# A change to a kernel

A Trainium2 kernel in raw Bass. Each change is traced through the code before it is run; then its result is given, and at the end why.

## The inputs

From the reference program:

~~~python
kernel_name = 'mk_decoder_postln_d1_seqx_r4_8bd3c4'
~~~

The reference program's inputs, by name, type and shape:

~~~text
x: float32 [4, 512, 512]
fside_BxS2xS2_0: float32 [4, 512, 512]
ctx_1024: float32 [4, 512, 256]
L0_attn_q_a_w: float32 [384, 512]
L0_attn_q_a_ln_w: float32 [384]
L0_attn_q_b_w: float32 [3072, 384]
L0_attn_kv_a_w: float32 [192, 512]
L0_attn_kv_a_ln_w: float32 [128]
L0_attn_kv_b_w: float32 [4096, 128]
L0_attn_o_w: float32 [512, 2048]
L0_ffn_Wg: float32 [8, 512, 512]
L0_ffn_Wu: float32 [8, 512, 512]
L0_ffn_Wd: float32 [8, 512, 512]
L0_ffn_Wr: float32 [512, 8]
L0_ffn_temperature: float32 [1]
~~~

## The kernel

This version passes the check below. Parts that the changes do not touch are left out, as marked.

~~~python
from contextlib import ExitStack
import numpy as np
import concourse.bass as bass
from concourse import mybir
# ... lines 5 to 10 stand in the diff
P = 128
B, S, D = 4, 512, 512
H, NOPE, ROPE, VD = 16, 128, 64, 128
QL, KL = 384, 128
QB = S // P
NT = B * QB
KD = D // P
KQ = QL // P
NP = H // 2
E, FF = 8, 512
KF = FF // P
INNER = 256
RMS_EPS, LN_EPS, Q_EPS, QMAX = 1e-6, 1e-5, 1e-6, 127.0
SCALE = float(NOPE + ROPE) ** -0.5
MASKED = -1e30
ROUND = 1.5 * 2.0 ** 23
SWAP = [(i + 16) % 32 for i in range(32)]
SEEN = [(q + 1) * P for q in range(QB)]
def past(engine, semaphore, count):
    if not (isinstance(count, int) and count == 0):
        engine.wait_ge(semaphore, count)
class Chain:
    def __init__(self, engine, semaphore, base=0):
        self.engine, self.semaphore, self.base, self.n = engine, semaphore, base, 0
    def link(self, instruction):
        self.n += 1
        instruction.then_inc(self.semaphore, 1)
        self.engine.wait_ge(self.semaphore, self.base + self.n)
class Space:
    def __init__(self, nc, stack):
        self.nc, self.stack = nc, stack
    def sb(self, name, shape, dtype=F32):
        return self.stack.enter_context(self.nc.sbuf_tensor(name, shape, dtype))
    def psum(self, name, shape, dtype=F32):
        return self.stack.enter_context(self.nc.psum_tensor(name, shape, dtype))
    def sem(self, name):
        return self.stack.enter_context(self.nc.semaphore(name))
    def banks(self, name, n):
        return [self.psum(f"{name}{i}", [P, 512]) for i in range(n)]
def split_matmul(nc, out, w_hi, w_lo, x_hi, x_lo, start, stop):
    nc.tensor.matmul(out, w_hi, x_hi, start=start, stop=False)
    nc.tensor.matmul(out, w_hi, x_lo, start=False, stop=False)
    return nc.tensor.matmul(out, w_lo, x_hi, start=False, stop=stop)
def latent_phase(nc, g, io):
    with ExitStack() as stack:
# ... lines 56 to 72 left out
        nt = m.sb("newton", [P, QB, 2])
# ... lines 74 to 78 left out
        turned = m.banks("turned_bank", 3)
# ... lines 80 to 89 left out
        root_ready = m.sem("root_ready")
        normed = m.sem("normed")
# ... lines 92 to 100 left out
        dve_step = m.sem("lat_dve_step")
        block = stack.enter_context(nc.Block())
        @block.sync
        def _(sp):
            sp.dma_start(wa[:], io["w_a"].rearrange("(k p) n -> p k n", p=P)).then_inc(weights_in, 16)
            sp.dma_start(wr[:], io["w_kr"].rearrange("(k p) n -> p k n", p=P)).then_inc(weights_in, 16)
            xt_view = io["x_t"].rearrange("b (k p) n -> b p k n", p=P)
            sp.dma_start(x_t[:], xt_view[0]).then_inc(x_in, 16)
            for dst, name in ((g.ident, "ident"), (mask_in, "mask"), (g.cos, "cos"), (g.sin, "sin"), (g.ones, "ones")):
                sp.dma_start(dst[:], io[name]).then_inc(consts_in, 16)
            sp.dma_start(kv_gain[:], io["kv_ln"].partition_broadcast(P)).then_inc(consts_in, 16)
            sp.dma_start(g.q_gain[:], io["q_ln"]).then_inc(consts_in, 16)
            sp.dma_start(g.res[:], io["x"].rearrange("b (t p) n -> p (b t) n", p=P)).then_inc(consts_in, 16)
            with sp.Fori(1, B) as b:
                sp.wait_ge(x_split, b)
                sp.dma_start(x_t[:], xt_view[bass.ts(b, 1)].rearrange("b p k n -> (b p) k n")).then_inc(x_in, 16)
            sp.wait_ge(consts_in, 8 * 16)
        @block.scalar
        def _(act):
# ... lines 120 to 122 left out
            with act.Fori(0, B) as b:
# ... lines 124 to 133 left out
                for c in range(KQ + 1):
                    act.wait_ge(turn_mm, (KQ + 1) * b + c + 1)
                    bank = turned[c % 3]
                    dst = g.qn_hi[:, c, bass.ts(b, S)] if c < KQ else g.key_hi[:, bass.ts(b, S)]
# ... lines 138 to 141 left out
        def _(dve):
# ... lines 143 to 193 left out
        def _(pool):
            pool.wait_ge(consts_in, 8 * 16)
            with pool.Fori(0, B) as b:
                pool.wait_ge(rot_read, b + 1)
                nc.gpsimd.tensor_tensor(rot_swapped[:], rot_swapped[:], g.sin[:], ALU.mult).then_inc(pool_step, 1)
                pool.wait_ge(pool_step, b + 1)
                nc.gpsimd.tensor_tensor(rot[:], rot[:], rot_swapped[:], ALU.add).then_inc(rot_ready, 1)
# ... lines 201 to 224 left out
def attention_phase(nc, g, io):
    NS = 2 * B
    with ExitStack() as stack:
# ... lines 228 to 253 left out
        turned = m.banks("prob_bank", 2)
# ... lines 255 to 300 left out
        block = stack.enter_context(nc.Block())
# ... lines 302 to 480 left out
        def _(act):
# ... lines 482 to 492 left out
            def softmax(j, h, first_two):
                if not first_two:
                    act.wait_ge(turn_mm, 3 * (j - 1))
                for i, group in enumerate(GROUPS):
                    act.wait_ge(max_ready, NG * j + i + 1)
                    for q in group:
                        last = nc.scalar.activation(probs_at(h, q, 0, SEEN[q]), score_at(q), ACT.Exp,
                                                    bias=neg_max[:, h, q:q + 1], accum_out=row_sum[:, h, q:q + 1])
                    last.then_inc(exp_done, 1)
            def turn(j, parts):
# ... lines 503 to 537 left out
        def _(dve):
# ... lines 539 to 547 left out
            def front_one(kind, p, a, index):
                if kind == "wq":
                    dve.wait_ge(front_mm, index + 1)
                    src = front[:, 0:KQ * KL].rearrange("p (c n) -> p c n", c=KQ)
# ... lines 552 to 574 left out
            def normalise(j, h):
# ... lines 576 to 578 left out
                for q in range(QB):
                    row = probs_at(h, q, 0, SEEN[q])
                    last = nc.vector.tensor_scalar(row, row, row_inv[:, h, q:q + 1], None, ALU.mult)
                last.then_inc(probs_ready, 1)
            def turn(j, parts):
# ... lines 584 to 593 left out
            def add(n, b, tiles):
                for t in tiles:
                    bank = outp if t % 2 == 0 else mixed
                    row = g.res[:, b * QB + t, :]
# ... lines 598 to 643 left out
        def _(pool):
            def rope(n):
                pool.wait_ge(rope_read, n + 1)
                nc.gpsimd.tensor_tensor(rot_swapped[:], rot_swapped[:], g.sin[:], ALU.mult).then_inc(rope_swapped, 1)
                pool.wait_ge(rope_swapped, n + 1)
                nc.gpsimd.tensor_tensor(rot[:], rot[:], rot_swapped[:], ALU.add).then_inc(rope_turned, 1)
                pool.wait_ge(rope_hi, n + 1)
                nc.gpsimd.tensor_tensor(qr[64:P, 0, :], rot[0:64, :], qr[0:64, 0, :].bitcast(F32), ALU.subtract)
                nc.gpsimd.tensor_tensor(qr[0:64, 1, :], rot[64:P, :], qr[64:P, 1, :].bitcast(F32),
# ... lines 653 to 659 stand in the diff
    chain.link(last)
    nc.vector.memset(carry[:, 1:2], 0.0)
# ... lines 662 to 893 stand in the diff
        h_lo = m.sb("h_lo", [P, KF, S], F32R)
        silu = m.sb("silu", [P, S])
        h = m.sb("h", [P, S])
        wr = m.sb("router", [P, KD, E])
        wr_hi = m.sb("router_hi", [P, KD, E], F32R)
        wr_lo = m.sb("router_lo", [P, KD, E], F32R)
        temp = m.sb("temperature", [P, 1])
# ... lines 901 to 914 stand in the diff
        xturn_mm = m.sem("xturn_mm")
# ... lines 916 to 924 left out
        h_hi_ready = m.sem("h_hi_ready")
# ... lines 926 to 933 stand in the diff
        block = stack.enter_context(nc.Block())
        SPLITS = 2 * KF + 1
        def split_slices():
            for f in range(KF):
                for which in (0, 1):
                    yield which, slice(f * P, (f + 1) * P)
            yield 2, slice(0, D)
        @block.sync
        def _(sp):
# ... lines 943 to 950 stand in the diff
                    sp.dma_start(raw[i][:], views[i][bass.ts(e, 1)].rearrange("e p k n -> (e p) k n")).then_inc(w_in[i], 16)
                sp.wait_ge(w_ready, SPLITS * e)
                sp.dma_start(raw[2][:], views[2][bass.ts(e, 1)].rearrange("e p k n -> (e p) k n")).then_inc(w_in[2], 16)
            out = io["out"].rearrange("b (t p) n -> p (b t) n", p=P)
            for b in range(B):
                sp.wait_ge(normed, b + 1)
                sp.dma_start(out[:, b * QB:(b + 1) * QB, :], g.res[:, b * QB:(b + 1) * QB, :]).then_inc(out_done, 16)
            sp.wait_ge(out_done, 16 * B)
        @block.tensor
        def _(pe):
            for t in range(NT):
                bank = down[t % QB]
# ... lines 963 to 977 left out
            with pe.Fori(0, E) as e:
                for b in range(B):
                    turn = B * e + b
                    tokens = slice(b * S, (b + 1) * S)
                    for f in range(KF):
# ... lines 983 to 986 left out
                        for which, bank in ((0, gate[f % 2]), (1, up[f % 2])):
                            for k in range(KD):
                                cols = slice(f * P, (f + 1) * P)
# ... lines 990 to 1004 left out
        def _(act):
            for t in range(NT):
                act.wait_ge(xturn_mm, t + 1)
                nc.scalar.activation(x_hi[:, :, t * P:(t + 1) * P],
                                     down[t % QB][:].rearrange("p (k n) -> p k n", k=KD), ACT.Copy).then_inc(xturn_hi, 1)
            def split(e, after):
                for i, (which, cols) in enumerate(split_slices()):
                    if i < 2:
                        act.wait_ge(w_in[which], 16 * (e + 1))
                    elif which == 2:
                        act.wait_ge(w_in[2], 16 * (e + 1))
                    if after is not None:
                        if which == 2:
                            act.wait_ge(down_mm, B * QB * e)
                        elif which == 0:
                            act.wait_ge(gate_up_mm, B * KF * e - KF + i // 2 + 1)
                    nc.scalar.activation(w_hi[which][:, :, cols], raw[which][:, :, cols],
                                         ACT.Copy).then_inc(w_hi_ready, 1)
            def silus(e, b):
                for f in range(KF):
# ... lines 1025 to 1027 left out
                    nc.scalar.activation(silu[:], gate[f % 2][:], ACT.Silu).then_inc(silu_ready, 1)
                    act.wait_ge(h_ready, n + 3)
                    nc.scalar.activation(h_hi[:, f, :], h[:], ACT.Copy).then_inc(h_hi_ready, 1)
            split(0, None)
            act.wait_ge(logit_scaled, 1)
            nc.scalar.activation(r[1][:], r[0][:], ACT.Exp, scale=-1.0).then_inc(exp_ready, 1)
            act.wait_ge(near_ready, 1)
            nc.scalar.activation(r[1][:], r[0][:], ACT.Exp, scale=-1.0 / 0.1)
            nc.scalar.activation(r[2][:], r[0][:], ACT.Exp, scale=-1.0 / 0.3).then_inc(exp_ready, 1)
            with act.Fori(0, E - 1) as e:
                for b in range(B):
                    silus(e, b)
# ... lines 1040 to 1048 stand in the diff
            dve.wait_ge(router_in, 32)
            nc.vector.tensor_copy(wr_hi[:], wr[:]).then_inc(h_ready, 1)
            dve.wait_ge(h_ready, 1)
            nc.vector.tensor_tensor(wr_lo[:], wr[:], wr_hi[:].bitcast(F32), ALU.subtract).then_inc(h_ready, 1)
            chain.link(nc.vector.reciprocal(temp[:], temp[:]))
            for t in range(NT):
                dve.wait_ge(xturn_hi, t + 1)
# ... lines 1056 to 1067 stand in the diff
            dve.wait_ge(exp_ready, 1)
            chain.link(nc.vector.tensor_scalar(r[1][:], r[1][:], 1.0, None, ALU.add))
            chain.link(nc.vector.reciprocal(r[2][:], r[1][:]))
# ... lines 1071 to 1099 left out
            chain.link(nc.vector.tensor_tensor(fallback[:], fallback[:], none[:].unsqueeze(2).to_broadcast([P, NT, E]),
                                               ALU.mult))
            chain.link(nc.vector.tensor_scalar(none[:], none[:], -1.0, 1.0, ALU.mult, ALU.add))
            chain.link(nc.vector.tensor_tensor(weight[:], weight[:], none[:].unsqueeze(2).to_broadcast([P, NT, E]),
                                               ALU.mult))
# ... lines 1105 to 1111 stand in the diff
                        n = KF * turn + f
                        dve.wait_ge(silu_ready, n + 1)
                        nc.vector.tensor_tensor(h[:], up[f % 2][:], silu[:], ALU.mult).then_inc(h_ready, 1)
                        dve.wait_ge(h_hi_ready, n + 1)
                        nc.vector.tensor_tensor(h_lo[:, f, :], h[:], h_hi[:, f, :].bitcast(F32),
                                                ALU.subtract).then_inc(h_split, 1)
                        dve.wait_ge(h_split, n + 1)
                    for t in range(QB):
                        tile = b * QB + t
                        dve.wait_ge(down_mm, QB * turn + t + 1)
# ... lines 1122 to 1137 stand in the diff
        class g:
            res = m.sb("res", [P, NT, D])
            ident = m.sb("ident", [P, P])
# ... lines 1141 to 1147 stand in the diff
            g.sin = a.sb("sin", [P, S])
            g.q_gain = a.sb("q_gain", [P, KQ])
# ... lines 1150 to 1154 left out
            g.kr_lo = a.sb("kr_lo", [P, B * S], F32R)
            g.val_hi = a.sb("val_hi", [P, NT, KL], F32R)
# ... lines 1157 to 1162 stand in the diff
    half = ROPE // 2
    return np.concatenate([np.r_[q * 16:q * 16 + 16, half + q * 16:half + q * 16 + 16] for q in range(2)])
# ... lines 1165 to 1179 left out
def lay_out(inputs):
# ... lines 1181 to 1183 left out
    wq = a["L0_attn_q_b_w"].reshape(H, NOPE + ROPE, QL)
# ... lines 1185 to 1206 left out
def kernel(**inputs):
# ... lines 1208 to 1211 left out
    io = {k: nc.dram_tensor(f"in_{k}", v.shape, mybir.dt.from_np(v.dtype), kind="ExternalInput").ap()
          for k, v in arrays.items()}
    io["out"] = nc.dram_tensor("out_y", (B, S, D), F32, kind="ExternalOutput").ap()
# ... lines 1215 to 1217 left out
~~~

## The check

Each version is built for the chip and then run in the instruction-level simulator with its race detector on. The run must end, and the outputs must be finite and agree with the reference within bounds. A version can fail by a data race, a semaphore race, a deadlock, NaN or inf, wrong values, a read of memory that it has not written, or a refusal by the build. The simulator fills memory that was never written with NaN and refuses most reads of bytes that still belong to an earlier tile.

## Change 1, to the kernel above

~~~diff
--- before.py
+++ after.py
@@ -5,6 +5,7 @@
 F32 = mybir.dt.float32
 F32R = mybir.dt.float32r
 BF16 = mybir.dt.bfloat16
+I32 = mybir.dt.int32
 ALU = mybir.AluOpType
 ACT = mybir.ActivationFunctionType
 AX_X = mybir.AxisListType.X
@@ -653,7 +654,17 @@
                                         ALU.subtract).then_inc(rope_ready, 1)
             with pool.Fori(0, B * NP) as n:
                 rope(n)
-def norm_rows(nc, dve, chain, carry, rows, n, stats, mean_var, inv, newton, variance_ready, root_ready, count):
+def inverse_root(nc, chain, x, y, t):
+    xi, yi = x.bitcast(I32), y.bitcast(I32)
+    chain.link(nc.vector.tensor_scalar(yi, xi, 1, None, ALU.logical_shift_right))
+    chain.link(nc.vector.tensor_scalar(yi, yi, -1.0, float(0x5F3759DF), ALU.mult, ALU.add))
+    for _ in range(3):
+        chain.link(nc.vector.scalar_tensor_tensor(t, y, -0.5, y, ALU.mult, ALU.mult))
+        chain.link(nc.vector.tensor_tensor(t, t, x, ALU.mult))
+        chain.link(nc.vector.scalar_tensor_tensor(y, t, 1.5, y, ALU.add, ALU.mult))
+ROOT_LINKS = 11
+def norm_rows(nc, chain, space, rows, n):
+    stats, mean_var, inv, variance, t0, carry = space
     nc.vector.memset(carry[:, 0:1], 0.0)
     for t in range(n):
         last = nc.vector.bn_stats(stats[:, t, :], rows(t))
@@ -662,232 +673,269 @@
     for t in range(n):
         last = nc.vector.bn_aggr(mean_var[:, t, :], stats[:, t, :])
     chain.link(last)
-    chain.link(nc.vector.tensor_scalar(newton[:, 0:n], mean_var[:, 0:n, 1], LN_EPS, None, ALU.add))
-    dve.sem_inc(variance_ready, 1)
-    dve.wait_ge(root_ready, count)
-    chain.link(nc.vector.reciprocal(inv[:, 0:n], inv[:, 0:n]))
-    chain.link(nc.vector.tensor_tensor(newton[:, 0:n], newton[:, 0:n], inv[:, 0:n], ALU.mult))
-    chain.link(nc.vector.tensor_tensor(newton[:, 0:n], newton[:, 0:n], inv[:, 0:n], ALU.mult))
-    chain.link(nc.vector.tensor_scalar(newton[:, 0:n], newton[:, 0:n], -0.5, 1.5, ALU.mult, ALU.add))
-    chain.link(nc.vector.tensor_tensor(inv[:, 0:n], inv[:, 0:n], newton[:, 0:n], ALU.mult))
+    chain.link(nc.vector.tensor_scalar(variance[:], mean_var[:, :, 1], LN_EPS, None, ALU.add))
+    inverse_root(nc, chain, variance[:], inv[:], t0[:])
     for t in range(n):
         last = nc.vector.tensor_scalar(rows(t), rows(t), mean_var[:, t, 0:1], inv[:, t:t + 1],
                                        ALU.subtract, ALU.mult)
     return last
-NORM_STEPS = 8
+def norm_space(m, name):
+    return (m.sb(f"{name}_stats", [P, QB, 6]), m.sb(f"{name}_mean_var", [P, QB, 2]), m.sb(f"{name}_inv", [P, QB]),
+            m.sb(f"{name}_variance", [P, QB]), m.sb(f"{name}_t", [P, QB]), m.sb(f"{name}_carry", [P, 2]))
 def quant_phase(nc, g, io):
+    U = 2
     with ExitStack() as stack:
         m = Space(nc, stack)
-        w1 = m.sb("w1_rows", [P, KD, D])
-        w2 = m.sb("w2_rows", [P, KD, INNER])
-        xs = m.sb("xs", [P, QB, D])
-        ws = m.sb("ws", [P, KD, D])
-        hidden = m.sb("hidden", [P, QB, D])
-        gated = m.sb("gated", [P, QB, INNER])
-        amax = m.sb("amax", [P, 2, D])
-        top = m.sb("top", [P, 2, KD])
-        ratio = m.sb("ratio", [P, KD])
-        root = m.sb("root", [P, KD])
-        tiny = m.sb("tiny", [P, KD])
-        factor = m.sb("factor", [P, 2, KD])
-        diag = m.sb("diag", [P, 2, KD, P])
-        rowmax = m.sb("rowmax", [P, 2, KD])
-        step = m.sb("step", [P, 2, KD])
-        per = m.sb("per", [P, 2, KD])
-        xq = m.sb("xq", [P, QB, D], BF16)
-        wq = m.sb("wq", [P, KD, D], BF16)
-        xq_t = m.sb("xq_t", [P, KD, S], BF16)
-        wq_t = m.sb("wq_t", [P, KD, D], BF16)
-        wstep = m.sb("wstep", [P, D])
-        stats = m.sb("stats", [P, NT, 6])
-        mean_var = m.sb("mean_var", [P, NT, 2])
-        inv = m.sb("inv", [P, NT])
-        newton = m.sb("norm_newton", [P, NT])
-        round_bias = m.sb("round_bias", [P, 1])
-        top_bank = m.banks("top_bank", 2)
-        spread = m.banks("spread_bank", 2)
-        turned = [m.psum(f"qturn_bank{i}", [P, 1024], BF16) for i in range(2)]
-        out = m.psum("qout_bank", [P, 512])
-        step_bank = m.psum("step_bank", [P, 512])
-        w_in = m.sem("w_in")
-        amax_ready = m.sem("amax_ready")
-        top_mm = m.sem("top_mm")
-        ratio_ready = m.sem("ratio_ready")
-        qroot_ready = m.sem("qroot_ready")
-        diag_ready = m.sem("diag_ready")
-        spread_mm = m.sem("spread_mm")
-        scaled = m.sem("scaled")
-        rounded = m.sem("rounded")
-        quantised = m.sem("quantised")
-        qturn_mm = m.sem("qturn_mm")
-        qturn_read = m.sem("qturn_read")
-        step_mm = m.sem("step_mm")
-        step_read = m.sem("step_read")
-        qout_mm = m.sem("qout_mm")
-        qout_read = m.sem("qout_read")
-        silu_done = m.sem("silu_done")
-        batch_done = m.sem("batch_done")
-        variance_ready = m.sem("variance_ready")
-        nroot_ready = m.sem("nroot_ready")
+        both = range(U)
+        w1 = [m.sb(f"w1_rows{u}", [P, KD, D]) for u in both]
+        w2 = [m.sb(f"w2_rows{u}", [P, KD, INNER]) for u in both]
+        hidden = [m.sb(f"hidden{u}", [P, QB, D]) for u in both]
+        gated = [m.sb(f"gated{u}", [P, QB, INNER]) for u in both]
+        amax = [m.sb(f"amax{u}", [P, 2, D]) for u in both]
+        diag = [m.sb(f"diag{u}", [P, 2, KD, P]) for u in both]
+        rows = [m.sb(f"s_rows{u}", [P, 2, D]) for u in both]
+        quant = [m.sb(f"quantised{u}", [P, 2, QB, D], BF16) for u in both]
+        quant_t = [m.sb(f"quantised_t{u}", [P, 2, KD, D], BF16) for u in both]
+        wstep = [m.sb(f"w_scale_rows{u}", [P, D]) for u in both]
+        top = [m.sb(f"top{u}", [P, 2, KD]) for u in both]
+        ratio = [m.sb(f"ratio{u}", [P, KD]) for u in both]
+        root = [m.sb(f"root{u}", [P, KD]) for u in both]
+        tiny = [m.sb(f"tiny{u}", [P, KD]) for u in both]
+        factor = [m.sb(f"factor{u}", [P, 2, KD]) for u in both]
+        rowmax = [m.sb(f"rowmax{u}", [P, 2, KD]) for u in both]
+        step = [m.sb(f"step{u}", [P, 2, KD]) for u in both]
+        per = [m.sb(f"per{u}", [P, 2, KD]) for u in both]
+        norm = [norm_space(m, f"norm{u}") for u in both]
+        round_bias = m.sb("round_bias", [P, 2])
+        bank = [m.banks(f"quant_bank{u}_", 4) for u in both]
+        def sems(name):
+            return [m.sem(f"{name}{u}") for u in both]
+        w_in, amax_ready, top_mm, diag_ready = sems("qw_in"), sems("amax_ready"), sems("top_mm"), sems("diag_ready")
+        spread_mm, rows_copied, scaled, per_ready = sems("spread_mm"), sems("rows_copied"), sems("scaled"), sems("per_ready")
+        rounded, clamped, quantised = sems("rounded"), sems("clamped"), sems("quantised")
+        qturn_mm, qturn_read = sems("qturn_mm"), sems("qturn_read")
+        step_mm, step_read, qout_mm, qout_read = sems("step_mm"), sems("step_read"), sems("qout_mm"), sems("qout_read")
+        silu_done, gate_done, res_added, batch_done = sems("silu_done"), sems("gate_done"), sems("res_added"), sems("batch_done")
+        weights_used = sems("weights_used")
         dve_step = m.sem("quant_dve_step")
         block = stack.enter_context(nc.Block())
         LINEARS = ((0, w1, KD), (1, w2, INNER // P))
-        TURNS = 2 * sum(n for _, _, n in LINEARS)
+        ROUNDS = B // U
+        def halves(n):
+            return [range(c, min(c + 2, n)) for c in range(0, n, 2)]
+        READS = 2 * sum(len(halves(n)) for _, _, n in LINEARS)
+        def reads_before(i, side):
+            return 2 * len(halves(KD)) * i + side * len(halves(LINEARS[i][2]))
         @block.sync
         def _(sp):
-            def load(b):
-                for w, name in ((w1, "w_gate_up"), (w2, "w_down")):
-                    view = io[name].rearrange("b (t p) n -> b p t n", p=P)[bass.ts(b, 1)]
-                    sp.dma_start(w[:], view.rearrange("b p t n -> (b p) t n")).then_inc(w_in, 16)
+            def load(c):
+                for u in both:
+                    for w, name in ((w1, "w_gate_up"), (w2, "w_down")):
+                        view = io[name].rearrange("b (t p) n -> b p t n", p=P)[bass.ds(c * U + u, 1)]
+                        sp.dma_start(w[u][:], view.rearrange("b p t n -> (b p) t n")).then_inc(w_in[u], 16)
             load(0)
-            with sp.Fori(1, B) as b:
-                sp.wait_ge(batch_done, b)
-                load(b)
+            for i, name in enumerate(("w_g", "w_u", "w_d")):
+                sp.dma_start(g.raw[i][:], io[name][0].rearrange("(k p) n -> p k n", p=P)).then_inc(g.expert_in[i], 16)
+            with sp.Fori(1, ROUNDS) as c:
+                for u in both:
+                    sp.wait_ge(batch_done[u], c)
+                load(c)
         @block.scalar
         def _(act):
-            act.wait_ge(variance_ready, 1)
-            nc.scalar.activation(inv[:], newton[:], ACT.Sqrt).then_inc(nroot_ready, 1)
-            with act.Fori(0, B) as b:
+            with act.Fori(0, ROUNDS) as c:
                 for i, w, n in LINEARS:
-                    act.wait_ge(ratio_ready, 2 * b + i + 1)
-                    nc.scalar.activation(root[:, 0:n], ratio[:, 0:n], ACT.Sqrt).then_inc(qroot_ready, 1)
-                    for side, data in ((0, xs), (1, ws)):
-                        act.wait_ge(scaled, 4 * b + 2 * i + side + 1)
-                        for t in range(QB):
-                            row = data[:, t, 0:n * P]
-                            last = nc.scalar.activation(row, row, ACT.Identity, bias=round_bias[:],
-                                                        scale=per[:, side, t:t + 1])
-                        last.then_inc(rounded, 1)
-                    act.wait_ge(step_mm, 2 * b + i + 1)
-                    nc.scalar.activation(wstep[:], step_bank[:], ACT.Copy).then_inc(step_read, 1)
-                    for c in range(n):
-                        act.wait_ge(qturn_mm, TURNS * b + (0, 2 * KD)[i] + c + 1)
-                        nc.scalar.activation(xq_t[:, c, :], turned[0][:, 0:S], ACT.Copy).then_inc(qturn_read, 1)
+                    width = n * P
+                    for u in both:
+                        for side in range(2):
+                            act.wait_ge(spread_mm[u], 2 * (2 * c + i) + side + 1)
+                            nc.scalar.activation(rows[u][:, side, 0:width], bank[u][2 + side][:, 0:width],
+                                                 ACT.Copy).then_inc(rows_copied[u], 1)
+                    for side in range(2):
+                        for u in both:
+                            data = hidden[u] if side == 0 else w[u]
+                            act.wait_ge(per_ready[u], 2 * (2 * c + i) + side + 1)
+                            for t in range(QB):
+                                row = data[:, t, 0:width]
+                                last = nc.scalar.activation(row, row, ACT.Identity, bias=round_bias[:, 0:1],
+                                                            scale=per[u][:, side, t:t + 1])
+                            last.then_inc(rounded[u], 1)
+                        for u in both:
+                            data = hidden[u] if side == 0 else w[u]
+                            act.wait_ge(clamped[u], 2 * (2 * c + i) + side + 1)
+                            nc.scalar.activation(quant[u][:, side, :, 0:width], data[:, :, 0:width], ACT.Identity,
+                                                 bias=round_bias[:, 1:2]).then_inc(quantised[u], 1)
+                        for u in both:
+                            for h, tiles in enumerate(halves(n)):
+                                act.wait_ge(qturn_mm[u], READS * c + reads_before(i, side) + h + 1)
+                                src = bank[u][2 * side + h][:].bitcast(BF16).rearrange("p (k n) -> p k n", k=2)
+                                nc.scalar.activation(quant_t[u][:, side, tiles[0]:tiles[-1] + 1, :],
+                                                     src[:, 0:len(tiles), :], ACT.Copy).then_inc(qturn_read[u], 1)
+                    for u in both:
+                        act.wait_ge(step_mm[u], 2 * c + i + 1)
+                        nc.scalar.activation(wstep[u][:], bank[u][0][:], ACT.Copy).then_inc(step_read[u], 1)
                     if i == 0:
-                        for t in range(QB):
-                            act.wait_ge(qout_read, 2 * QB * b + t + 1)
-                            nc.scalar.activation(gated[:, t, :], hidden[:, t, 0:INNER], ACT.Silu).then_inc(silu_done, 1)
-                act.wait_ge(variance_ready, b + 2)
-                nc.scalar.activation(inv[:, 0:QB], newton[:, 0:QB], ACT.Sqrt).then_inc(nroot_ready, 1)
+                        for u in both:
+                            act.wait_ge(qout_read[u], 2 * QB * c + QB)
+                            nc.scalar.activation(gated[u][:], hidden[u][:, :, 0:INNER], ACT.Silu).then_inc(silu_done[u], 1)
         @block.vector
         def _(dve):
             start = Chain(dve, dve_step)
-            start.link(nc.vector.memset(round_bias[:], ROUND))
-            last = norm_rows(nc, dve, start, g.carry, lambda t: g.res[:, t, :], NT, stats, mean_var, inv, newton,
-                             variance_ready, nroot_ready, 1)
-            start.link(last)
-            BATCH = 46
-            with dve.Fori(0, B) as b:
-                chain = Chain(dve, dve_step, start.n + b * BATCH)
-                res = g.res[:, bass.ts(b, QB), :]
+            nc.vector.memset(round_bias[:, 0:1], ROUND)
+            start.link(nc.vector.memset(round_bias[:, 1:2], -ROUND))
+            LINKS = U * (2 * (3 + ROOT_LINKS) + 2 * (2 + ROOT_LINKS + 4) + 4 * 3 + 2)
+            with dve.Fori(0, ROUNDS) as c:
+                chain = Chain(dve, dve_step, start.n + c * LINKS)
+                def tile(u, t, n=1):
+                    return g.res[:, bass.ds((c * U + u) * QB + t, n), :]
+                for u in both:
+                    chain.link(norm_rows(nc, chain, norm[u], lambda t: tile(u, t), QB))
                 for i, w, n in LINEARS:
-                    x = res if i == 0 else gated[:]
                     width = n * P
-                    dve.wait_ge(w_in, 32 * (b + 1))
-                    for side, data in ((0, x), (1, w[:])):
-                        nc.vector.tensor_reduce(amax[:, side, 0:width], data.rearrange("p t k -> p k t"), AX_X,
-                                                ALU.max, apply_absolute_value=True).then_inc(amax_ready, 1)
-                    dve.wait_ge(top_mm, 2 * (2 * b + i) + 2)
+                    def source(u, side):
+                        return w[u][:] if side else tile(u, 0, QB) if i == 0 else gated[u][:]
+                    for side in (1, 0):
+                        for u in both:
+                            if side:
+                                dve.wait_ge(w_in[u], 32 * (c + 1))
+                            elif i == 1:
+                                dve.wait_ge(gate_done[u], c + 1)
+                            nc.vector.tensor_reduce(amax[u][:, side, 0:width],
+                                                    source(u, side).rearrange("p t k -> p k t"), AX_X, ALU.max,
+                                                    apply_absolute_value=True).then_inc(amax_ready[u], 1)
+                    for u in both:
+                        dve.wait_ge(top_mm[u], 2 * (2 * c + i) + 2)
+                        for side in range(2):
+                            last = nc.vector.tensor_reduce(
+                                top[u][:, side, 0:n], bank[u][side][:, 0:width].rearrange("p (k q) -> p k q", k=n),
+                                AX_X, ALU.max)
+                        chain.link(last)
+                        chain.link(nc.vector.tensor_scalar(top[u][:, :, 0:n], top[u][:, :, 0:n], Q_EPS, None, ALU.max))
+                        chain.link(nc.vector.reciprocal(tiny[u][:, 0:n], top[u][:, 1, 0:n]))
+                        chain.link(nc.vector.tensor_tensor(ratio[u][:, 0:n], top[u][:, 0, 0:n], tiny[u][:, 0:n], ALU.mult))
+                        inverse_root(nc, chain, ratio[u][:, 0:n], root[u][:, 0:n], tiny[u][:, 0:n])
+                        chain.link(nc.vector.tensor_tensor(tiny[u][:, 0:n], ratio[u][:, 0:n], root[u][:, 0:n], ALU.mult))
+                        chain.link(nc.vector.tensor_scalar(factor[u][:, 1, 0:n], tiny[u][:, 0:n], Q_EPS, None, ALU.max))
+                        nc.vector.reciprocal(factor[u][:, 0, 0:n], factor[u][:, 1, 0:n]).then_inc(scaled[u], 1)
+                        dve.wait_ge(scaled[u], 3 * (2 * c + i) + 1)
+                        for side in range(2):
+                            for k in range(n):
+                                last = nc.vector.tensor_scalar(diag[u][:, side, k, :], g.ident[:],
+                                                               factor[u][:, side, k:k + 1], None, ALU.mult)
+                            last.then_inc(diag_ready[u], 1)
                     for side in range(2):
-                        last = nc.vector.tensor_reduce(
-                            top[:, side, 0:n], top_bank[side][:, 0:width].rearrange("p (k q) -> p k q", k=n),
-                            AX_X, ALU.max)
-                    chain.link(last)
-                    chain.link(nc.vector.tensor_scalar(top[:, :, 0:n], top[:, :, 0:n], Q_EPS, None, ALU.max))
-                    chain.link(nc.vector.reciprocal(tiny[:, 0:n], top[:, 1, 0:n]))
-                    nc.vector.tensor_tensor(ratio[:, 0:n], top[:, 0, 0:n], tiny[:, 0:n],
-                                            ALU.mult).then_inc(ratio_ready, 1)
-                    dve.wait_ge(qroot_ready, 2 * b + i + 1)
-                    chain.link(nc.vector.reciprocal(tiny[:, 0:n], root[:, 0:n]))
-                    chain.link(nc.vector.tensor_tensor(tiny[:, 0:n], tiny[:, 0:n], ratio[:, 0:n], ALU.mult))
-                    chain.link(nc.vector.tensor_tensor(tiny[:, 0:n], tiny[:, 0:n], root[:, 0:n], ALU.add))
-                    chain.link(nc.vector.tensor_scalar(factor[:, 1, 0:n], tiny[:, 0:n], 0.5, Q_EPS, ALU.mult, ALU.max))
-                    chain.link(nc.vector.reciprocal(factor[:, 0, 0:n], factor[:, 1, 0:n]))
-                    for side in range(2):
-                        for k in range(n):
-                            last = nc.vector.tensor_scalar(diag[:, side, k, :], g.ident[:],
-                                                           factor[:, side, k:k + 1], None, ALU.mult)
-                        last.then_inc(diag_ready, 1)
-                    for side, data, dst in ((0, x, xs), (1, w[:], ws)):
-                        dve.wait_ge(spread_mm, 2 * (2 * b + i) + side + 1)
-                        for t in range(QB):
-                            last = nc.vector.tensor_tensor(dst[:, t, 0:width], data[:, t, :],
-                                                           spread[side][:, 0:width], ALU.mult)
-                        chain.link(last)
-                        chain.link(nc.vector.tensor_reduce(rowmax[:, side, :], dst[:, :, 0:width], AX_X, ALU.max,
-                                                           apply_absolute_value=True))
-                        chain.link(nc.vector.tensor_scalar(rowmax[:, side, :], rowmax[:, side, :], Q_EPS, None, ALU.max))
-                        chain.link(nc.vector.tensor_scalar(step[:, side, :], rowmax[:, side, :], 1.0 / QMAX, None,
-                                                           ALU.mult))
-                        nc.vector.reciprocal(per[:, side, :], step[:, side, :]).then_inc(scaled, 1)
-                    dve.wait_ge(spread_mm, 2 * (2 * b + i) + 2)
-                    for t in range(KD):
-                        last = nc.vector.tensor_scalar(diag[:, 0, t, :], g.ident[:], step[:, 1, t:t + 1], None, ALU.mult)
-                    last.then_inc(diag_ready, 1)
-                    for side, data, dst in ((0, xs, xq), (1, ws, wq)):
-                        dve.wait_ge(rounded, 4 * b + 2 * i + side + 1)
-                        v = data[:, :, 0:width]
-                        chain.link(nc.vector.tensor_scalar(v, v, ROUND - QMAX, ROUND + QMAX, ALU.max, ALU.min))
-                        nc.vector.tensor_scalar(dst[:, :, 0:width], v, -ROUND, None, ALU.add).then_inc(quantised, 1)
-                    for c in range(n):
-                        dve.wait_ge(qturn_mm, TURNS * b + (0, 2 * KD)[i] + n + c + 1)
-                        nc.vector.tensor_copy(wq_t[:, c, :], turned[1][:, 0:D]).then_inc(qturn_read, 1)
-                    dve.wait_ge(step_read, 2 * b + i + 1)
+                        for u in both:
+                            if side == 0:
+                                dve.wait_ge(rows_copied[u], 2 * (2 * c + i) + 1)
+                                row = rows[u][:, 0, 0:width]
+                                last = nc.vector.tensor_tensor(
+                                    hidden[u][:, :, 0:width], source(u, 0),
+                                    row.unsqueeze(1).to_broadcast([P, QB, width]), ALU.mult)
+                                last.then_inc(scaled[u], 1)
+                                dve.wait_ge(scaled[u], 3 * (2 * c + i) + 2)
+                            else:
+                                dve.wait_ge(scaled[u], 3 * (2 * c + i) + 3)
+                            data = hidden[u] if side == 0 else w[u]
+                            chain.link(nc.vector.tensor_reduce(rowmax[u][:, side, :], data[:, :, 0:width], AX_X, ALU.max,
+                                                               apply_absolute_value=True))
+                            chain.link(nc.vector.tensor_scalar(step[u][:, side, :], rowmax[u][:, side, :], Q_EPS,
+                                                               1.0 / QMAX, ALU.max, ALU.mult))
+                            nc.vector.reciprocal(per[u][:, side, :], step[u][:, side, :]).then_inc(per_ready[u], 1)
+                        for u in both:
+                            data = (hidden[u] if side == 0 else w[u])[:, :, 0:width]
+                            dve.wait_ge(rounded[u], 2 * (2 * c + i) + side + 1)
+                            nc.vector.tensor_scalar(data, data, ROUND - QMAX, ROUND + QMAX, ALU.max,
+                                                    ALU.min).then_inc(clamped[u], 1)
+                    for u in both:
+                        dve.wait_ge(clamped[u], 2 * (2 * c + i) + 2)
+                        for t in range(KD):
+                            last = nc.vector.tensor_scalar(diag[u][:, 0, t, :], g.ident[:], step[u][:, 1, t:t + 1],
+                                                           None, ALU.mult)
+                        last.then_inc(diag_ready[u], 1)
                     for t in range(QB):
-                        dve.wait_ge(qout_mm, 2 * QB * b + QB * i + t + 1)
-                        nc.vector.scalar_tensor_tensor(hidden[:, t, :], out[:], step[:, 0, t:t + 1], wstep[:],
-                                                       ALU.mult, ALU.mult).then_inc(qout_read, 1)
-                    dve.wait_ge(qout_read, 2 * QB * b + QB * (i + 1))
-                    if i == 0:
-                        dve.wait_ge(silu_done, QB * (b + 1))
-                        chain.link(nc.vector.tensor_tensor(gated[:], gated[:], hidden[:, :, INNER:], ALU.mult))
-                    else:
-                        chain.link(nc.vector.tensor_tensor(res, res, hidden[:], ALU.add))
-                last = norm_rows(nc, dve, chain, g.carry, lambda t: g.res[:, bass.ds(b * QB + t, 1), :], QB, stats, mean_var,
-                                 inv, newton, variance_ready, nroot_ready, b + 2)
-                last.then_inc(batch_done, 1)
-                assert chain.n == BATCH, chain.n
+                        for u in both:
+                            if t == 0:
+                                dve.wait_ge(step_read[u], 2 * c + i + 1)
+                            dve.wait_ge(qout_mm[u], 2 * QB * c + QB * i + t + 1)
+                            nc.vector.scalar_tensor_tensor(hidden[u][:, t, :], bank[u][1 + t % 3][:],
+                                                           step[u][:, 0, t:t + 1], wstep[u][:], ALU.mult,
+                                                           ALU.mult).then_inc(qout_read[u], 1)
+                for u in both:
+                    dve.wait_ge(res_added[u], c + 1)
+                    last = norm_rows(nc, chain, norm[u], lambda t: tile(u, t), QB)
+                    last.then_inc(batch_done[u], 1)
+                for u in both:
+                    dve.wait_ge(batch_done[u], c + 1)
+                print("links", chain.n, LINKS)
+        @block.gpsimd
+        def _(pool):
+            with pool.Fori(0, ROUNDS) as c:
+                for i, w, n in LINEARS:
+                    width = n * P
+                    for u in both:
+                        pool.wait_ge(rows_copied[u], 2 * (2 * c + i) + 2)
+                        pool.wait_ge(scaled[u], 3 * (2 * c + i) + 2)
+                        for t in range(KD):
+                            last = nc.gpsimd.tensor_tensor(w[u][:, t, :], w[u][:, t, :], rows[u][:, 1, 0:width], ALU.mult)
+                        last.then_inc(scaled[u], 1)
+                    for u in both:
+                        if i == 0:
+                            pool.wait_ge(silu_done[u], c + 1)
+                            nc.gpsimd.tensor_tensor(gated[u][:], gated[u][:], hidden[u][:, :, INNER:],
+                                                    ALU.mult).then_inc(gate_done[u], 1)
+                        else:
+                            for t in range(QB):
+                                pool.wait_ge(qout_read[u], 2 * QB * c + QB + t + 1)
+                                row = g.res[:, bass.ds((c * U + u) * QB + t, 1), :]
+                                last = nc.gpsimd.tensor_tensor(row, row, hidden[u][:, t:t + 1, :], ALU.add)
+                            last.then_inc(res_added[u], 1)
         @block.tensor
         def _(pe):
-            with pe.Fori(0, B) as b:
+            with pe.Fori(0, ROUNDS) as c:
                 for i, w, n in LINEARS:
                     width = n * P
+                    for u in both:
+                        pe.wait_ge(amax_ready[u], 2 * (2 * c + i) + 2)
+                        for side in range(2):
+                            for k in range(n):
+                                last = nc.tensor.transpose(bank[u][side][:, k * P:(k + 1) * P],
+                                                           amax[u][:, side, k * P:(k + 1) * P], g.ident[:])
+                            last.then_inc(top_mm[u], 1)
+                    for u in both:
+                        for side in range(2):
+                            pe.wait_ge(diag_ready[u], 3 * (2 * c + i) + side + 1)
+                            nc.tensor.matmul(bank[u][2 + side][:, 0:width], g.ones[:], diag[u][:, side, 0:n, :],
+                                             start=True, stop=True).then_inc(spread_mm[u], 1)
                     for side in range(2):
-                        pe.wait_ge(amax_ready, 2 * (2 * b + i) + side + 1)
-                        for k in range(n):
-                            last = nc.tensor.transpose(top_bank[side][:, k * P:(k + 1) * P],
-                                                       amax[:, side, k * P:(k + 1) * P], g.ident[:])
-                        last.then_inc(top_mm, 1)
-                    for side in range(2):
-                        pe.wait_ge(diag_ready, 3 * (2 * b + i) + side + 1)
-                        nc.tensor.matmul(spread[side][:, 0:width], g.ones[:], diag[:, side, 0:n, :],
-                                         start=True, stop=True).then_inc(spread_mm, 1)
-                    pe.wait_ge(diag_ready, 3 * (2 * b + i) + 3)
-                    nc.tensor.matmul(step_bank[:], g.ones[:], diag[:, 0, :, :], start=True, stop=True).then_inc(step_mm, 1)
-                    for side, data in ((0, xq), (1, wq)):
-                        pe.wait_ge(quantised, 2 * (2 * b + i) + side + 1)
-                        for c in range(n):
-                            if (i, side, c) != (0, 0, 0):
-                                pe.wait_ge(qturn_read, TURNS * b + (0, 2 * KD)[i] + side * n + c)
-                            for t in range(QB):
-                                last = nc.tensor.transpose(turned[side][:, t * P:(t + 1) * P],
-                                                           data[:, t, c * P:(c + 1) * P], g.ident_b[:])
-                            last.then_inc(qturn_mm, 1)
-                    pe.wait_ge(qturn_read, TURNS * b + (0, 2 * KD)[i] + 2 * n)
+                        for u in both:
+                            pe.wait_ge(quantised[u], 2 * (2 * c + i) + side + 1)
+                            for h, tiles in enumerate(halves(n)):
+                                out = bank[u][2 * side + h][:].bitcast(BF16)
+                                for k in tiles:
+                                    for t in range(QB):
+                                        at = (k % 2) * D + t * P
+                                        last = nc.tensor.transpose(out[:, at:at + P],
+                                                                   quant[u][:, side, t, k * P:(k + 1) * P], g.ident_b[:])
+                                last.then_inc(qturn_mm[u], 1)
+                    for u in both:
+                        pe.wait_ge(diag_ready[u], 3 * (2 * c + i) + 3)
+                        pe.wait_ge(qturn_read[u], READS * c + reads_before(i, 1) + len(halves(n)))
+                        nc.tensor.matmul(bank[u][0][:], g.ones[:], diag[u][:, 0, :, :], start=True,
+                                         stop=True).then_inc(step_mm[u], 1)
                     for t in range(QB):
-                        if (i, t) != (0, 0):
-                            pe.wait_ge(qout_read, 2 * QB * b + QB * i + t)
-                        for c in range(n):
-                            last = nc.tensor.matmul(out[:], xq_t[:, c, t * P:(t + 1) * P], wq_t[:, c, :],
-                                                    start=c == 0, stop=c == n - 1)
-                        last.then_inc(qout_mm, 1)
+                        for u in both:
+                            if t == 3:
+                                pe.wait_ge(qout_read[u], 2 * QB * c + QB * i + 1)
+                            for k in range(n):
+                                last = nc.tensor.matmul(bank[u][1 + t % 3][:], quant_t[u][:, 0, k, t * P:(t + 1) * P],
+                                                        quant_t[u][:, 1, k, :], start=k == 0, stop=k == n - 1)
+                            last.then_inc(qout_mm[u], 1)
 def expert_phase(nc, g, io):
     lower, upper, centre = 0.5 - float(np.log(4.0 / 3.0)), 0.5, 1.0 / float(np.e)
     with ExitStack() as stack:
         m = Space(nc, stack)
         x_hi = m.sb("xt_hi", [P, KD, NT * P], F32R)
         x_lo = m.sb("xt_lo", [P, KD, NT * P], F32R)
-        raw = [m.sb(f"raw_{k}", [P, KD, FF]) for k in ("gate", "up", "down")]
+        raw = g.raw
         w_hi = [m.sb(f"hi_{k}", [P, KD, FF], F32R) for k in ("gate", "up", "down")]
         w_lo = [m.sb(f"lo_{k}", [P, KD, FF], F32R) for k in ("gate", "up", "down")]
         h_hi = m.sb("h_hi", [P, KF, S], F32R)
@@ -901,14 +949,11 @@
         weight = m.sb("weight", [P, NT, E])
         r = [m.sb(f"route{i}", [P, NT, E]) for i in range(5)]
         rs = [m.sb(f"route_sum{i}", [P, NT]) for i in range(3)]
-        stats = m.sb("stats2", [P, NT, 6])
-        mean_var = m.sb("mean_var2", [P, NT, 2])
-        inv = m.sb("inv2", [P, NT])
-        newton = m.sb("norm_newton2", [P, NT])
+        norm = norm_space(m, "norm_out")
         gate = m.banks("gate_bank", 2)
         up = m.banks("up_bank", 2)
         down = m.banks("down_bank", QB)
-        w_in = [m.sem(f"{k}_in") for k in ("gate", "up", "down")]
+        w_in = g.expert_in
         router_in = m.sem("router_in")
         w_hi_ready = m.sem("w_hi_ready")
         w_ready = m.sem("w_ready")
@@ -926,8 +971,6 @@
         h_split = m.sem("h_split")
         down_mm = m.sem("down_mm")
         down_added = m.sem("down_added")
-        variance_ready = m.sem("variance2_ready")
-        root_ready = m.sem("root2_ready")
         normed = m.sem("normed2")
         out_done = m.sem("out_done")
         dve_step = m.sem("expert_dve_step")
@@ -943,8 +986,6 @@
             views = [io[k].rearrange("e (k p) n -> e p k n", p=P) for k in ("w_g", "w_u", "w_d")]
             sp.dma_start(wr[:], io["w_router"].rearrange("(k p) e -> p k e", p=P)).then_inc(router_in, 16)
             sp.dma_start(temp[:], io["temperature"].partition_broadcast(P)).then_inc(router_in, 16)
-            for i in range(3):
-                sp.dma_start(raw[i][:], views[i][0]).then_inc(w_in[i], 16)
             with sp.Fori(1, E) as e:
                 sp.wait_ge(w_ready, SPLITS * e - 1)
                 for i in range(2):
@@ -1040,9 +1081,6 @@
                 split(e + 1, True)
             for b in range(B):
                 silus(E - 1, b)
-            for b in range(B):
-                act.wait_ge(variance_ready, b + 1)
-                nc.scalar.activation(inv[:, 0:QB], newton[:, 0:QB], ACT.Sqrt).then_inc(root_ready, 1)
         @block.vector
         def _(dve):
             chain = Chain(dve, dve_step)
@@ -1056,12 +1094,6 @@
                 tile = slice(t * P, (t + 1) * P)
                 nc.vector.tensor_tensor(x_lo[:, :, tile], down[t % QB][:].rearrange("p (k n) -> p k n", k=KD),
                                         x_hi[:, :, tile].bitcast(F32), ALU.subtract).then_inc(xturn_lo, 1)
-            def split(e):
-                for i, (which, cols) in enumerate(split_slices()):
-                    dve.wait_ge(w_hi_ready, SPLITS * e + i + 1)
-                    nc.vector.tensor_tensor(w_lo[which][:, :, cols], raw[which][:, :, cols],
-                                            w_hi[which][:, :, cols].bitcast(F32), ALU.subtract).then_inc(w_ready, 1)
-            split(0)
             dve.wait_ge(logit_mm, 1)
             nc.vector.tensor_scalar(r[0][:], gate[0][:, 0:NT * E].rearrange("p (t e) -> p t e", e=E), temp[:, 0:1],
                                     None, ALU.mult).then_inc(logit_scaled, 1)
@@ -1105,7 +1137,7 @@
             chain.link(nc.vector.tensor_tensor(weight[:], weight[:], fallback[:], ALU.add))
             chain.link(nc.vector.tensor_reduce(rs[0][:], weight[:], AX_X, ALU.add))
             row_scale(weight, rs[0])
-            def batches(e):
+            def batches(e, last_expert):
                 for b in range(B):
                     turn = B * e + b
                     for f in range(KF):
@@ -1122,16 +1154,25 @@
                         row = g.res[:, tile, :]
                         nc.vector.scalar_tensor_tensor(row, down[t][:], weight[:, tile, bass.ds(e, 1)], row,
                                                        ALU.mult, ALU.add).then_inc(down_added, 1)
+                    if last_expert:
+                        dve.wait_ge(down_added, QB * (turn + 1))
+                        last = norm_rows(nc, chain, norm, lambda t: g.res[:, b * QB + t, :], QB)
+                        last.then_inc(normed, 1)
+                        dve.wait_ge(normed, b + 1)
             with dve.Fori(0, E - 1) as e:
-                batches(e)
-                split(e + 1)
-            batches(E - 1)
-            dve.wait_ge(down_added, QB * B * E)
-            for b in range(B):
-                last = norm_rows(nc, dve, chain, g.carry, lambda t: g.res[:, b * QB + t, :], QB, stats, mean_var, inv, newton,
-                                 variance_ready, root_ready, b + 1)
-                chain.link(last)
-                dve.sem_inc(normed, 1)
+                batches(e, False)
+            batches(E - 1, True)
+        @block.gpsimd
+        def _(pool):
+            def split(e):
+                for i, (which, cols) in enumerate(split_slices()):
+                    for k in range(KD):
+                        pool.wait_ge(w_hi_ready, SPLITS * e + i + 1)
+                        last = nc.gpsimd.tensor_tensor(w_lo[which][:, k, cols], raw[which][:, k, cols],
+                                                       w_hi[which][:, k, cols].bitcast(F32), ALU.subtract)
+                    last.then_inc(w_ready, 1)
+            with pool.Fori(0, E) as e:
+                split(e)
 def build(nc, io):
     with ExitStack() as stack:
         m = Space(nc, stack)
@@ -1141,7 +1182,6 @@
             ident_b = m.sb("ident_b", [P, P], BF16)
             mask = m.sb("mask", [P, P], BF16)
             ones = m.sb("ones", [P, P])
-            carry = m.sb("carry", [P, 2])
         with ExitStack() as inner:
             a = Space(nc, inner)
             g.cos = a.sb("cos", [P, S])
@@ -1157,6 +1197,8 @@
             g.val_lo = a.sb("val_lo", [P, NT, KL], F32R)
             latent_phase(nc, g, io)
             attention_phase(nc, g, io)
+        g.raw = [m.sb(f"raw_{k}", [P, KD, FF]) for k in ("gate", "up", "down")]
+        g.expert_in = [m.sem(f"{k}_in") for k in ("gate", "up", "down")]
         quant_phase(nc, g, io)
         expert_phase(nc, g, io)
 def rotary_order():
~~~

### Trace

1. The hunks, in order.
- `I32` is added.
- `inverse_root` and `ROOT_LINKS = 11` are added. `norm_rows` loses `variance_ready`/`root_ready` and takes `space`.
- `norm_space` replaces `NORM_STEPS`.
- `quant_phase` is rewritten for U = 2 batches per round and ROUNDS = 2. It has paired buffers, four PSUM banks per u, paired semaphores, one `dve_step`, a new `LINKS`, and a Pool program.
- `expert_phase` takes `raw` and `w_in` from `g`. Its norm runs per batch, and the weight split moves from Vector to Pool.
- `build` drops `carry` and adds `g.raw` and `g.expert_in`.

2. `inverse_root`: are there 11 links? Two links set the seed and three trips link three each, so 2 + 9 = 11, matching `ROOT_LINKS`. Each operand is linked before its next reader. `x`, `y` and `t` are distinct buffers in both callers: variance/inv/t0 and ratio/root/tiny.

3. `norm_rows`: it links after `bn_stats`, after `bn_aggr` and after the variance add, which is 3, plus 11 from the root. That is 14 per call. The returned `last` is not linked inside. `variance[:]` is [P, 4], filled from `mean_var[:, :, 1]` with n = QB = 4, so every column is written.

4. Quant memory. Per partition, w1 takes 16 KiB, w2 8, hidden 16, gated 8, amax 8, diag 8, rows 8, quant 16, quant_t 16 and wstep 4, for 108 KiB. `g.res` at 32 and `g.raw` at 24 give 164 KiB plus small tiles. The Trainium skill's SBUF page gives about 208 KiB usable, so it fits. The expert phase holds the same `raw` bytes as before. PSUM is 2 × 4 = 8 banks, all of them.

5. Quant PSUM reuse, c = 0, i = 0, one u. Transposes of amax fill banks 0 and 1, and spread fills 2 and 3 after `diag_ready`. Vector reads 0 and 1 before it makes the diag. ACT copies 2 and 3 into `rows`. Side-0 turns then overwrite 0 and 1, after `quantised` 1, which lies behind Vector's reads. Side-1 turns overwrite 2 and 3, after `quantised` 2, behind ACT's copies. The step matmul takes bank 0 after `qturn_read` reaches 4 (`reads_before(0, 1)` = 2, plus 2). Output tiles use banks 1, 2, 3, 1, and t = 3 waits `qout_read` ≥ 1. For i = 1, amax transposes need `amax_ready` 4, which Vector produces after its earlier reads. No bank is left open here.

6. Quant SBUF reuse. Is `diag[u][:, 0]` rewritten while the side-0 spread still reads it? Vector has passed `rows_copied` 1, which ACT posts after `spread_mm` 1. Is `hidden` overwritten by the i = 1 product while Pool reads it for the gate? The side-0 amax waits `gate_done` ≥ c + 1, earlier on Vector. Is `w` scaled by Pool while Vector reduces it? Pool waits `scaled` 2, which follows the reduction. ACT's rounding of `w` follows `per_ready` 2, behind `scaled` 3.

7. `scaled` receives from two engines: Vector posts 1 and 2, Pool posts 3 only after seeing 2. For i = 1 Vector posts 4 after it waited for 3. Every target has one possible set of increments. `res_added` gates the final norm, and `batch_done` gates the reload of `w`.

8. The Vector chain across rounds. Is the body's link count equal to `LINKS`? The base is `start.n + c * LINKS`, with `start.n` = 1 from the single linked memset. The body is traced once inside `dve.Fori(0, ROUNDS)`, so `chain.n` is fixed for every trip.
Links per u:
- First norm: 14 inside plus the outer `chain.link(norm_rows(...))`, 15.
- Per linear: `last` of top, max, reciprocal, ratio (4), the root (11), `tiny` and `factor` (2), 17. Two linears give 34.
- Per linear and side: rowmax and step, 2. Four of these give 8. The reciprocal posts `per_ready` and is not linked, and the clamp posts `clamped`.
- Last norm: 14, its `last` posting `batch_done`.
Sum 15 + 34 + 8 + 14 = 71, so U × 71 = 142.

9. The constant: `U * (2 * (3 + ROOT_LINKS) + 2 * (2 + ROOT_LINKS + 4) + 4 * 3 + 2)` = 2 × (28 + 34 + 12 + 2) = 2 × 76 = 152. The disagreement is 10. The 28 covers both norms without the outer link; 34 agrees; 12 + 2 = 14 stands where the code makes 8 + 1 = 9. Per u that is 5 too many. The former `assert chain.n == BATCH, chain.n` is now `print("links", chain.n, LINKS)`, so nothing stops the build on 142 against 152.

10. Run by hand. Before the loop `dve_step` = 1. Trip c = 0 waits for 2 up to 143, each met by the link just posted, and ends with `dve_step` = 143. Trip c = 1 has base 1 + 152 = 153. Its first link, after the `bn_stats` of u = 0, raises the semaphore to 144 and waits for 154. Does anything else increment `dve_step`? Only `start` and `chain` name it in the quant phase, both on Vector, which is the engine now waiting. No ACT, Pool, PE or SP line posts it. The wait can never be met.

11. Everything else follows it: PE stands at `amax_ready` ≥ 6 for c = 1, ACT at `spread_mm`, Pool at `rows_copied`. SP has passed `batch_done` ≥ 1 and issued its loads.

12. Expert side. Pool's split waits `w_hi_ready` before each slice and posts `w_ready` 9 times per expert (SPLITS = 9), like the removed Vector code. The last-expert norm waits `down_added` ≥ QB × (turn + 1). `g.raw` is loaded in the quant block, posts `g.expert_in` 16 each, and ACT waits 16 × (e + 1). The chain there has no loop base, and norm links appear only after the `Fori`, so its numbering holds.

13. Legality of new forms. Pool instructions take only SBUF tiles: w, rows, gated, hidden, res, raw, w_hi, w_lo. BF16 transposes write a bf16 view of a 2 KiB bank with 128-wide even runs, and each starts on a word boundary. Step immediates and [P,1] scalars are ordinary operands. Nothing printed shows a build refusal.

14. Weighing. Round 0 shows no unordered access in the printed lines, and numerics are not reached. The base stride 152 against 142 posted links stalls Vector at the first link of round 1 on every schedule. The forecast is a hang in the quant phase; the residual risk is a build refusal of some new operand before the run.

Verdict before the run: it deadlocks (chance of passing: 3 in 100).

### Result

The version deadlocked.

~~~text
DeadlockException: Deadlock detected!
simulate(): machine quiescent with 43 timeline(s) still parked — deadlock:
  core 0 I-4493: parked on SemWait { wait: SyncWait { sync_type: semaphore, id: 162, ant_name: Some("spread_mm0"), wait_mode: sem_ge_reg, wait_value: None, wait_reg: Some("Activation_tmp_4490") }, receive_overhead_ns: 8 }
  core 0 I-4686: parked on SemWait { wait: SyncWait { sync_type: semaphore, id: 198, ant_name: Some("quant_dve_step"), wait_mode: sem_ge_reg, wait_value: None, wait_reg: Some("DVE_tmp_4683") }, receive_overhead_ns: 7 }
  core 0 I-5697: parked on SemWait { wait: SyncWait { sync_type: semaphore, id: 156, ant_name: Some("amax_ready0"), wait_mode: sem_ge_reg, wait_value: None, wait_reg: Some("PE_tmp_5694") }, receive_overhead_ns: 29 }
[cut]
~~~

## Trying a fix

Steps 8 to 10 found it. `quant_dve_step` is parked because `LINKS` strides 152 while one trip posts 142; `spread_mm0` and `amax_ready0` wait behind Vector. This repair supplies 142: two links, not three, for each linear and side, one outer link per u, and it brings back the assert.

~~~diff
--- before.py
+++ after.py
@@ -783,5 +783,5 @@
             nc.vector.memset(round_bias[:, 0:1], ROUND)
             start.link(nc.vector.memset(round_bias[:, 1:2], -ROUND))
-            LINKS = U * (2 * (3 + ROOT_LINKS) + 2 * (2 + ROOT_LINKS + 4) + 4 * 3 + 2)
+            LINKS = U * (2 * (3 + ROOT_LINKS) + 2 * (2 + ROOT_LINKS + 4) + 4 * 2 + 1)
             with dve.Fori(0, ROUNDS) as c:
                 chain = Chain(dve, dve_step, start.n + c * LINKS)
@@ -866,5 +866,5 @@
                 for u in both:
                     dve.wait_ge(batch_done[u], c + 1)
-                print("links", chain.n, LINKS)
+                assert chain.n == LINKS, chain.n
         @block.gpsimd
         def _(pool):
~~~

The new constant is 2 × (28 + 34 + 8 + 1) = 142, so round 1 starts at base 143, the value that round 0 leaves in `dve_step`, and its first link waits for 144. The assert refuses any miscount at build. No tile or semaphore is added. The remaining risk is what the hang hid: the second round's reuse, the numerics of the shifted integer seed, and the Pool split in `expert_phase`, whose matching PE waits are partly unprinted. Chance of passing: 80 in 100.

The patched version passed the check.

The pass confirms the count of 142 links per trip and shows that `ROUNDS` = 2 runs to the end with values within bounds; the patched version was not run on a chip. The new `LINKS` cures the fault and adds no wait. It gives up no overlap and no part of the change. No run tested the `assert` alone, and it orders nothing; it guards a later rewrite. No other printed place has this slip.

## Why change 1 failed

By the code, a wait above every increment that can still arrive never ends. Before the change, `assert chain.n == BATCH, chain.n` stopped the build on a miscount.

The Trainium skill's page on debugging hangs lists unsatisfiable semaphore waits as a cause, so a chip would hang too (not run).

The trace in hindsight. The forecast was right, and steps 8 to 10 decided it. The new formula and the pass bear out the count. Step 11's PE and ACT stalls match the printed `amax_ready0` and `spread_mm0`; its Pool stall is not among the printed lines, so the message as shown does not confirm it. The pass of the patched version settles the doubts of steps 4 to 7, 12 and 13 about space, bank reuse, ordering and legality for the build and simulator only, since the patch touches none of those lines.

To carry over. When a body inside a `Fori` is rewritten and its semaphore base advances by a hand-written constant per trip, recount the posted links against that constant, especially if the assert comparing them has become a print.
